# A change to a kernel

A Trainium2 kernel in Tile for eight cores. Each change is traced through the code before it is run; then its result is given, and at the end why.

## The inputs

From the reference program:

~~~python
kernel_name = 'mk_xattn_ffn_d1_seqx_r4_ec5ece'
~~~

The reference program's inputs, by name, type and shape, before any split over the cores:

~~~text
x: bfloat16 [8, 512, 256]
ctx_1024: bfloat16 [8, 1601, 256]
L0_xattn_Wq: bfloat16 [256, 256]
L0_xattn_bq: bfloat16 [256]
L0_xattn_Wk: bfloat16 [256, 256]
L0_xattn_bk: bfloat16 [256]
L0_xattn_Wv: bfloat16 [256, 256]
L0_xattn_bv: bfloat16 [256]
L0_xattn_Wo: bfloat16 [256, 256]
L0_xattn_bo: bfloat16 [256]
L0_ffn_w_gate: bfloat16 [704, 256]
L0_ffn_w_up: bfloat16 [704, 256]
L0_ffn_w_down: bfloat16 [256, 704]
~~~

## The kernel

This version passes the check below. Lines that stand in the diff are not repeated here, as marked.

~~~python
# ... lines 1 to 3 stand in the diff
F32 = mybir.dt.float32
BF = mybir.dt.bfloat16
I32 = mybir.dt.int32
ALU = mybir.AluOpType
ACTF = mybir.ActivationFunctionType
AX = mybir.AxisListType
ALL = ("core_a", "core_b", "hbm")
B, S, D, SK, H, HD, FI = 8, 512, 256, 1601, 16, 16, 704
NT = 13
HORD = (0, 2, 4, 6, 1, 3, 5, 7)
GROUPS = [list(range(8))]
BIG = float(2**22)
SHRINK = 1.0 + 2.0**-20
def input_shard_spec():
    return {
        "x": (ALL, None, None),
        "ctx_1024": (ALL, None, None),
        "L0_ffn_w_gate": (ALL, None),
        "L0_ffn_w_up": (ALL, None),
        "L0_ffn_w_down": (ALL, None),
# ... lines 24 to 171 stand in the diff
        with tc.collective(replica_groups=GROUPS, shared_outs=[wall[:]], sems=1) as cc:
            inc = cc.remote_dma_broadcast_einops(wall[:], wq_s[:], remote_sem=cc.sems[0], repeat="R p f -> S p R f")
            cc.wait_inc(cc.sems[0], inc, acquire=[wall[:]])
        wd = dp.tile([3, 8, 128, 176], BF, name="wd")
# ... lines 176 to 339 stand in the diff
~~~

## The check

Each version is built for the chip and then run in the instruction-level simulator with its race detector on. The run must end, and the outputs must be finite and agree with the reference within bounds. A version can fail by a data race, a semaphore race, a deadlock, NaN or inf, wrong values, a read of memory that it has not written, or a refusal by the build. The simulator fills memory that was never written with NaN and refuses most reads of bytes that still belong to an earlier tile. Tile gives a tile its slot at its first write; tiles of one tag take their slots in the order in which the code first writes them, while other ready work may be reordered; a deadlock over slots is found when the kernel is built.

## Change 1, to the kernel above

~~~diff
--- before.py
+++ after.py
@@ -1,3 +1,4 @@
+from contextlib import ExitStack
 import concourse.bass as bass
 from concourse import mybir
 from concourse.masks import make_identity
@@ -24,148 +25,191 @@
     }
 def kernel(tc, ins, outs):
     nc = tc.nc
+    ET = mybir.EngineType
+    with tc.sbuf_pool(name="const", bufs=1) as cp, tc.sbuf_pool(
+        name="work", bufs=3
+    ) as wp, tc.sbuf_pool(name="pt", bufs=5) as ptp, tc.psum_pool(
+        name="psM", bufs=1
+    ) as psM, tc.tile_pool(
+        name="dr", bufs=1, space=bass.MemoryType.DRAM
+    ) as dp:
+        with tc.manual_schedule(engines={ET.PE, ET.Activation, ET.DVE, ET.Pool}):
+            _kernel(tc, nc, ins, outs, cp, wp, ptp, psM, dp)
+def _kernel(tc, nc, ins, outs, cp, wp, ptp, psM, dp):
     x_d, ctx_d, out_d = ins["x"], ins["ctx_1024"], outs[0]
     V, A, G, T = nc.vector, nc.scalar, nc.gpsimd, nc.tensor
-    with tc.sbuf_pool(name="const", bufs=1) as cp, tc.sbuf_pool(
-        name="work", bufs=2
-    ) as wp, tc.sbuf_pool(name="pt", bufs=6) as ptp, tc.psum_pool(
-        name="psS", bufs=2
-    ) as psS, tc.psum_pool(name="psM", bufs=1) as psM, tc.tile_pool(
-        name="dr", bufs=1, space=bass.MemoryType.DRAM
-    ) as dp:
-        xs = cp.tile([128, 4, D], BF, name="xs")
-        nc.sync.dma_start(out=xs[:], in_=x_d[0].rearrange("(t p) d -> p t d", p=128))
-        wnat = {}
-        for i, k in enumerate(("Wq", "Wk", "Wv", "Wo")):
-            w = cp.tile([128, 2, D], BF, name="n" + k)
-            A.dma_start(out=w[:], in_=ins["L0_xattn_" + k][:, :].rearrange("(b p) d -> p b d", p=128))
-            wnat[k] = w
-        cx = cp.tile([128, 12, D], BF, name="cx")
-        cxl = cp.tile([65, D], BF, name="cxl")
-        csrc = ctx_d[0, 0:1536].rearrange("(p t) d -> p t d", t=12)
-        for i in range(3):
-            nc.sync.dma_start(out=cx[:, 4 * i : 4 * i + 4], in_=csrc[:, 4 * i : 4 * i + 4])
-        nc.sync.dma_start(out=cxl[:], in_=ctx_d[0, 1536:1601])
-        bcol = cp.tile([128, 4, 2], BF, name="bcol")
-        for i, k in enumerate(("bq", "bk", "bv")):
-            A.dma_start(out=bcol[:, i], in_=ins["L0_xattn_" + k][:].rearrange("(b p) -> p b", p=128), allow_slow_non_contiguous=True)
-        bo_b = cp.tile([128, D], BF, name="bo_b")
-        A.dma_start(out=bo_b[:], in_=ins["L0_xattn_bo"][:].unsqueeze(0).to_broadcast([128, D]))
-        wsh = cp.tile([128, 3, 11, 16], BF, name="wsh")
-        for i, k in enumerate(("w_gate", "w_up", "w_down")):
-            A.dma_start(
-                out=wsh[:, i],
-                in_=ins["L0_ffn_" + k][:, :].flatten().rearrange("(p n c) -> p n c", p=128, c=16),
+    xs = cp.tile([128, 4, D], BF, name="xs")
+    xsrc = x_d[0].rearrange("(t p) d -> p t d", p=128)
+    wnat = {k: cp.tile([128, 2, D], BF, name="n" + k) for k in ("Wq", "Wk", "Wv", "Wo")}
+    cx = cp.tile([128, 12, D], BF, name="cx")
+    cxl = cp.tile([65, D], BF, name="cxl")
+    csrc = ctx_d[0, 0:1536].rearrange("(p t) d -> p t d", t=12)
+    bcol = cp.tile([128, 4, 2], BF, name="bcol")
+    bo_b = cp.tile([128, D], BF, name="bo_b")
+    wsh = cp.tile([128, 3, 11, 16], BF, name="wsh")
+    def wload(eng, k):
+        eng.dma_start(out=wnat[k][:], in_=ins["L0_xattn_" + k][:, :].rearrange("(b p) d -> p b d", p=128))
+    def bload(i, k):
+        nc.sync.dma_start(
+            out=bcol[:, i], in_=ins["L0_xattn_" + k][:].rearrange("(b p) -> p b", p=128), allow_slow_non_contiguous=True
+        )
+    nc.sync.dma_start(out=xs[:, 0:2], in_=xsrc[:, 0:2])
+    wload(A, "Wq")
+    nc.sync.dma_start(out=cx[:, 0:4], in_=csrc[:, 0:4])
+    wload(A, "Wk")
+    bload(0, "bq")
+    bload(1, "bk")
+    wload(nc.sync, "Wv")
+    nc.sync.dma_start(out=cx[:, 4:8], in_=csrc[:, 4:8])
+    nc.sync.dma_start(out=cx[:, 8:12], in_=csrc[:, 8:12])
+    nc.sync.dma_start(out=cxl[:], in_=ctx_d[0, 1536:1601])
+    nc.sync.dma_start(out=xs[:, 2:4], in_=xsrc[:, 2:4])
+    for i, k in enumerate(("w_gate", "w_up", "w_down")):
+        nc.sync.dma_start(
+            out=wsh[:, i], in_=ins["L0_ffn_" + k][:, :].flatten().rearrange("(p n c) -> p n c", p=128, c=16)
+        )
+    wload(nc.sync, "Wo")
+    bload(2, "bv")
+    nc.sync.dma_start(out=bo_b[:], in_=ins["L0_xattn_bo"][:].unsqueeze(0).to_broadcast([128, D]))
+    warm = cp.tile([128, 1], F32, name="warm")
+    mhalf = cp.tile([128, 4], F32, name="mhalf")
+    G.memset(mhalf[:], -0.5)
+    A.activation(out=warm[:], in_=mhalf[:, 0:1], func=ACTF.Exp)
+    ident = cp.tile([128, 128], BF, name="ident")
+    make_identity(nc, ident[:])
+    pi = cp.tile([128, 1], I32, name="pi")
+    G.iota(pi[:], pattern=[[0, 1]], base=0, channel_multiplier=1)
+    vaug = cp.tile([128, NT, H, HD + 1], BF, name="vaug")
+    G.memset(vaug[:, :, :, HD : HD + 1], 1.0)
+    V.tensor_scalar(out=pi[:], in0=pi[:], scalar1=16, scalar2=4, op0=ALU.bitwise_and, op1=ALU.logical_shift_right)
+    msk = cp.tile([128, 2], F32, name="msk")
+    V.tensor_copy(out=msk[:, 1:2], in_=pi[:])
+    V.tensor_scalar(out=msk[:, 0:1], in0=msk[:, 1:2], scalar1=-1.0, scalar2=1.0, op0=ALU.mult, op1=ALU.add)
+    bcf = cp.tile([128, 2, 2], F32, name="bcf")
+    bqm = cp.tile([128, 2, 2], F32, name="bqm")
+    def rstd(mv, n):
+        ve = wp.tile([128, 2], F32, name="ve", tag="ve")
+        r = wp.tile([128, 2], F32, name="rs", tag="rs")
+        G.tensor_scalar(out=ve[:, :n], in0=mv[:, :n, 1], scalar1=1e-5, scalar2=1.0, op0=ALU.add, op1=ALU.mult)
+        G.tensor_tensor(out=r[:, :n], in0=ve[:, :n], in1=mhalf[:, :n], op=ALU.pow)
+        return r
+    xn = cp.tile([128, 4, D], BF, name="xn")
+    def ln1(t0):
+        st = wp.tile([128, 2, 6], F32, name="st", tag="st")
+        mv = wp.tile([128, 2, 2], F32, name="mv", tag="mv")
+        for t in range(2):
+            V.bn_stats(out=st[:, t], in_=xs[:, t0 + t])
+        for t in range(2):
+            V.bn_aggr(out=mv[:, t], in_=st[:, t])
+        r1 = rstd(mv, 2)
+        yield
+        for t in range(2):
+            V.tensor_scalar(
+                out=xn[:, t0 + t], in0=xs[:, t0 + t], scalar1=mv[:, t, 0:1], scalar2=r1[:, t : t + 1], op0=ALU.subtract, op1=ALU.mult
             )
-        ident = cp.tile([128, 128], BF, name="ident")
-        make_identity(nc, ident[:])
-        pi = cp.tile([128, 1], I32, name="pi")
-        G.iota(pi[:], pattern=[[0, 1]], base=0, channel_multiplier=1)
-        V.tensor_scalar(out=pi[:], in0=pi[:], scalar1=16, scalar2=4, op0=ALU.bitwise_and, op1=ALU.logical_shift_right)
-        msk = cp.tile([128, 2], F32, name="msk")
-        V.tensor_copy(out=msk[:, 1:2], in_=pi[:])
-        V.tensor_scalar(out=msk[:, 0:1], in0=msk[:, 1:2], scalar1=-1.0, scalar2=1.0, op0=ALU.mult, op1=ALU.add)
-        bcf = cp.tile([128, 3, 2], F32, name="bcf")
-        V.tensor_copy(out=bcf[:], in_=bcol[:, 0:3])
-        mhalf = cp.tile([128, 4], F32, name="mhalf")
-        G.memset(mhalf[:], -0.5)
-        vaug = cp.tile([128, NT, H, HD + 1], BF, name="vaug")
-        G.memset(vaug[:], 1.0)
-        def rstd(mv, n):
-            ve = wp.tile([128, 4], F32, name="ve", tag="ve")
-            r = wp.tile([128, 4], F32, name="rs", tag="rs")
-            G.tensor_scalar(out=ve[:, :n], in0=mv[:, :n, 1], scalar1=1e-5, scalar2=1.0, op0=ALU.add, op1=ALU.mult)
-            G.tensor_tensor(out=r[:, :n], in0=ve[:, :n], in1=mhalf[:, :n], op=ALU.pow)
-            return r
-        st = wp.tile([128, 4, 6], F32, name="st", tag="st")
-        mv = wp.tile([128, 4, 2], F32, name="mv", tag="mv")
-        for t in range(4):
-            V.bn_stats(out=st[:, t], in_=xs[:, t])
-            V.bn_aggr(out=mv[:, t], in_=st[:, t])
-        r1 = rstd(mv, 4)
-        xn = cp.tile([128, 4, D], BF, name="xn")
-        for t in range(4):
-            V.tensor_scalar(out=xn[:, t], in0=xs[:, t], scalar1=mv[:, t, 0:1], scalar2=r1[:, t : t + 1], op0=ALU.subtract, op1=ALU.mult)
-        wT = {}
-        def wtrans(k):
-            ps = psS.tile([128, 2, 256], BF, name="wtp", tag="S")
-            w = cp.tile([128, 2, D], BF, name="T" + k)
-            for ki in range(2):
-                for ob in range(2):
-                    T.transpose(out=ps[:, ki, ob * 128 : ob * 128 + 128], in_=wnat[k][:, ob, ki * 128 : ki * 128 + 128], identity=ident[:])
-            V.tensor_copy(out=w[:], in_=ps[:])
-            wT[k] = w
-        wtrans("Wq")
-        xnT = cp.tile([128, 2, S], BF, name="xnT")
-        ps = psS.tile([128, 2, S], BF, name="xtp", tag="S")
-        for ki in range(2):
-            for t in range(4):
-                T.transpose(out=ps[:, ki, t * 128 : t * 128 + 128], in_=xn[:, t, ki * 128 : ki * 128 + 128], identity=ident[:])
-        V.tensor_copy(out=xnT[:], in_=ps[:])
-        qz = cp.tile([128, 2, 2, S], BF, name="qz")
-        ps = psS.tile([128, 2, S], F32, name="qps", tag="S")
-        for b in range(2):
-            for ki in range(2):
-                T.matmul(ps[:, b], lhsT=wT["Wq"][:, ki, b * 128 : b * 128 + 128], rhs=xnT[:, ki], start=ki == 0, stop=ki == 1)
-            for par in range(2):
-                V.tensor_scalar(out=qz[:, b, par], in0=ps[:, b], scalar1=bcf[:, 0, b : b + 1], scalar2=msk[:, par : par + 1], op0=ALU.add, op1=ALU.mult)
-        wtrans("Wk")
-        wtrans("Wv")
-        cT = cp.tile([128, 2, SK], BF, name="cT")
-        kT = cp.tile([128, 2, SK], BF, name="kT")
-        def ctx_chunk(c):
-            n = 512 if c < 3 else 65
-            o = c * 512
-            ps = psS.tile([128, 2, 512], BF, name="ctp", tag="S")
+    def act_copy(out, in_):
+        A.activation(out=out, in_=in_, func=ACTF.Copy)
+    def dve_copy(out, in_):
+        V.tensor_copy(out=out, in_=in_)
+    wT = {k: cp.tile([128, 2, D], BF, name="T" + k) for k in wnat}
+    xnT = cp.tile([128, 2, S], BF, name="xnT")
+    qz = cp.tile([128, 2, 2, S], BF, name="qz")
+    cT = cp.tile([128, 2, SK], BF, name="cT")
+    kT = cp.tile([128, 2, SK], BF, name="kT")
+    def m_tile(shape, dt, name):
+        return psM.tile(shape, dt, name=name, tag="m")
+    def wtrans(k, pt, copy):
+        ps = pt([128, 2, 256], BF, "wtp")
+        for ki in range(2):
+            for ob in range(2):
+                T.transpose(out=ps[:, ki, ob * 128 : ob * 128 + 128], in_=wnat[k][:, ob, ki * 128 : ki * 128 + 128], identity=ident[:])
+        copy(wT[k][:], ps[:])
+    def xtrans(t0, pt, copy):
+        ps = pt([128, 2, 256], BF, "xtp")
+        for ki in range(2):
+            for t in range(2):
+                T.transpose(out=ps[:, ki, t * 128 : t * 128 + 128], in_=xn[:, t0 + t, ki * 128 : ki * 128 + 128], identity=ident[:])
+        copy(xnT[:, :, t0 * 128 : t0 * 128 + 256], ps[:])
+    def qproj(b, q0, pt, split):
+        ps = pt([128, 256], F32, "qps")
+        for ki in range(2):
+            T.matmul(ps[:], lhsT=wT["Wq"][:, ki, b * 128 : b * 128 + 128], rhs=xnT[:, ki, q0 : q0 + 256], start=ki == 0, stop=ki == 1)
+        V.tensor_scalar(out=qz[:, b, 0, q0 : q0 + 256], in0=ps[:], scalar1=bcf[:, 0, b : b + 1], scalar2=msk[:, 0:1], op0=ALU.add, op1=ALU.mult)
+        if split:
+            A.activation(out=qz[:, b, 1, q0 : q0 + 256], in_=ps[:], func=ACTF.Identity, scale=msk[:, 1:2], bias=bqm[:, b, 1:2])
+        else:
+            V.tensor_scalar(out=qz[:, b, 1, q0 : q0 + 256], in0=ps[:], scalar1=bcf[:, 0, b : b + 1], scalar2=msk[:, 1:2], op0=ALU.add, op1=ALU.mult)
+    def ctrans(c, pt, copies):
+        n = 512 if c < 3 else 65
+        o = c * 512
+        ps = pt([128, 2, 512], BF, "ctp")
+        for ki in range(2):
             for j in range(4 if c < 3 else 1):
                 src = cx[:, 4 * c + j] if c < 3 else cxl[:]
                 m = 128 if c < 3 else 65
-                for ki in range(2):
-                    T.transpose(out=ps[:, ki, j * 128 : j * 128 + m], in_=src[:, ki * 128 : ki * 128 + 128], identity=ident[:m, :m])
-            V.tensor_copy(out=cT[:, :, o : o + n], in_=ps[:, :, :n])
-            ps = psS.tile([128, 2, 512], F32, name="kps", tag="S")
-            for b in range(2):
-                for ki in range(2):
-                    T.matmul(ps[:, b, :n], lhsT=wT["Wk"][:, ki, b * 128 : b * 128 + 128], rhs=cT[:, ki, o : o + n], start=ki == 0, stop=ki == 1)
-                V.tensor_scalar(out=kT[:, b, o : o + n], in0=ps[:, b, :n], scalar1=bcf[:, 1, b : b + 1], scalar2=None, op0=ALU.add)
-            for j in range(0, 4 if c < 3 else 1, 2):
-                ps = psS.tile([128, 2, H, HD], F32, name="vps", tag="S")
-                nj = 2 if c < 3 else 1
-                m = 128 if c < 3 else 65
-                for jj in range(nj):
-                    kk = o + (j + jj) * 128
-                    for ki in range(2):
-                        T.matmul(ps[:m, jj], lhsT=cT[:, ki, kk : kk + m], rhs=wT["Wv"][:, ki], start=ki == 0, stop=ki == 1)
-                t0 = 4 * c + j
-                V.tensor_copy(out=vaug[:m, t0 : t0 + nj, :, :HD], in_=ps[:m, :nj])
-        for c in range(4):
-            ctx_chunk(c)
-        wtrans("Wo")
-        ps = psM.tile([128, D], F32, name="crow", tag="m")
-        for ki in range(2):
-            T.matmul(ps[:], lhsT=bcol[:, 2, ki : ki + 1].to_broadcast([128, 128]), rhs=wT["Wo"][:, ki], start=ki == 0, stop=ki == 1)
-        crow = cp.tile([128, D], F32, name="crow_sb")
-        V.tensor_tensor(out=crow[:], in0=ps[:], in1=bo_b[:], op=ALU.add)
-        xr = cp.tile([128, 4, D], F32, name="xr")
-        for t in range(4):
-            G.tensor_tensor(out=xr[:, t], in0=xs[:, t], in1=crow[:], op=ALU.add)
-        def quant(src, dst, nb, floor, tag):
-            P = 128
-            am = wp.tile([P, nb], F32, name="am", tag="am" + tag)
-            sc = wp.tile([P, nb], F32, name="sc", tag="sc" + tag)
-            rs = wp.tile([P, nb], F32, name="rq", tag="rq" + tag)
-            t = wp.tile([P, nb, 16], F32, name="qt", tag="qt" + tag)
-            M = wp.tile([P, nb, 16], F32, name="qM", tag="qM" + tag)
-            V.tensor_reduce(out=am[:], in_=src, axis=AX.X, op=ALU.max, apply_absolute_value=True)
-            V.tensor_scalar(out=sc[:], in0=am[:], scalar1=1.0 / 6.0, scalar2=floor, op0=ALU.mult, op1=ALU.max)
-            V.tensor_scalar(out=rs[:], in0=sc[:], scalar1=SHRINK, scalar2=None, op0=ALU.mult)
-            V.reciprocal(out=rs[:], in_=rs[:])
-            V.tensor_tensor(out=t[:], in0=src, in1=rs[:].unsqueeze(2).to_broadcast([P, nb, 16]), op=ALU.mult)
-            V.tensor_scalar(out=M[:].bitcast(I32), in0=t[:].bitcast(I32), scalar1=0x7FFFFFFF, scalar2=None, op0=ALU.bitwise_and)
-            V.tensor_scalar(out=M[:], in0=M[:], scalar1=1.0, scalar2=BIG, op0=ALU.max, op1=ALU.mult)
-            V.tensor_tensor(out=t[:], in0=t[:], in1=M[:], op=ALU.add)
-            V.tensor_tensor(out=t[:], in0=t[:], in1=M[:], op=ALU.subtract)
-            V.tensor_tensor(out=dst, in0=t[:], in1=sc[:].unsqueeze(2).to_broadcast([P, nb, 16]), op=ALU.mult)
+                T.transpose(out=ps[:, ki, j * 128 : j * 128 + m], in_=src[:, ki * 128 : ki * 128 + 128], identity=ident[:m, :m])
+        if len(copies) == 1:
+            copies[0](cT[:, :, o : o + n], ps[:, :, :n])
+        else:
+            for ki in range(2):
+                copies[ki](cT[:, ki, o : o + n], ps[:, ki, :n])
+    def kproj(c, b, pt, act):
+        n = 512 if c < 3 else 65
+        o = c * 512
+        ps = pt([128, 512], F32, "kps")
+        for ki in range(2):
+            T.matmul(ps[:, :n], lhsT=wT["Wk"][:, ki, b * 128 : b * 128 + 128], rhs=cT[:, ki, o : o + n], start=ki == 0, stop=ki == 1)
+        if act:
+            A.activation(out=kT[:, b, o : o + n], in_=ps[:, :n], func=ACTF.Identity, bias=bcf[:, 1, b : b + 1])
+        else:
+            V.tensor_scalar(out=kT[:, b, o : o + n], in0=ps[:, :n], scalar1=bcf[:, 1, b : b + 1], scalar2=None, op0=ALU.add)
+    def vproj(t0, pt, copy):
+        nj, m = (2, 128) if t0 < 12 else (1, 65)
+        ps = pt([128, 2, H, HD], F32, "vps")
+        for j in range(nj):
+            kk = (t0 + j) * 128
+            for ki in range(2):
+                T.matmul(ps[:m, j], lhsT=cT[:, ki, kk : kk + m], rhs=wT["Wv"][:, ki], start=ki == 0, stop=ki == 1)
+        copy(vaug[:m, t0 : t0 + nj, :, :HD], ps[:m, :nj])
+    with tc.psum_pool(name="psP", bufs=6) as psP:
+        def p_tile(shape, dt, name):
+            return psP.tile(shape, dt, name=name, tag="p")
+        ln = ln1(0)
+        next(ln)
+        wtrans("Wq", p_tile, act_copy)
+        wtrans("Wk", p_tile, act_copy)
+        ctrans(0, p_tile, (act_copy, dve_copy))
+        for _ in ln:
+            pass
+        xtrans(0, p_tile, dve_copy)
+        V.tensor_copy(out=bcf[:], in_=bcol[:, 0:2])
+        V.tensor_tensor(out=bqm[:], in0=bcf[:, 0].unsqueeze(2).to_broadcast([128, 2, 2]), in1=msk[:].unsqueeze(1).to_broadcast([128, 2, 2]), op=ALU.mult)
+        kproj(0, 0, p_tile, True)
+        wtrans("Wv", p_tile, act_copy)
+        qproj(0, 0, p_tile, True)
+    def quant(src, dst, nb, floor, tag, last=False):
+        P = 128
+        am = wp.tile([P, nb], F32, name="am", tag="am" + tag)
+        sc = wp.tile([P, nb], F32, name="sc", tag="sc" + tag)
+        rs = wp.tile([P, nb], F32, name="rq", tag="rq" + tag)
+        t = wp.tile([P, nb, 16], F32, name="qt", tag="qt" + tag)
+        M = wp.tile([P, nb, 16], F32, name="qM", tag="qM" + tag)
+        V.tensor_reduce(out=am[:], in_=src, axis=AX.X, op=ALU.max, apply_absolute_value=True)
+        V.tensor_scalar(out=sc[:], in0=am[:], scalar1=1.0 / 6.0, scalar2=floor, op0=ALU.mult, op1=ALU.max)
+        V.tensor_scalar(out=rs[:], in0=sc[:], scalar1=SHRINK, scalar2=None, op0=ALU.mult)
+        V.reciprocal(out=rs[:], in_=rs[:])
+        V.tensor_tensor(out=t[:], in0=src, in1=rs[:].unsqueeze(2).to_broadcast([P, nb, 16]), op=ALU.mult)
+        V.tensor_scalar(out=M[:].bitcast(I32), in0=t[:].bitcast(I32), scalar1=0x7FFFFFFF, scalar2=None, op0=ALU.bitwise_and)
+        V.tensor_scalar(out=M[:], in0=M[:], scalar1=1.0, scalar2=BIG, op0=ALU.max, op1=ALU.mult)
+        E = V if last else G
+        E.tensor_tensor(out=t[:], in0=t[:], in1=M[:], op=ALU.add)
+        E.tensor_tensor(out=t[:], in0=t[:], in1=M[:], op=ALU.subtract)
+        E.tensor_tensor(out=dst, in0=t[:], in1=sc[:].unsqueeze(2).to_broadcast([P, nb, 16]), op=ALU.mult)
+    gT = cp.tile([128, 2, 2, FI], BF, name="gT")
+    dT = cp.tile([128, 6, D], BF, name="dT")
+    gn = [cp.tile([128, 6, D], BF, name="gn%d" % k) for k in range(2)]
+    dn = cp.tile([128, 2, FI], BF, name="dn")
+    def weights_gather():
         wq_s = cp.tile([128, 528], BF, name="wq_s")
         quant(wsh[:].rearrange("p k n c -> p (k n) c"), wq_s[:].rearrange("p (n c) -> p n c", c=16), 33, 1e-12, "w")
         wall = cp.tile([128, 8, 528], BF, name="wall")
@@ -176,164 +220,270 @@
         for k in range(3):
             nc.sync.dma_start(out=wd[k].rearrange("r p f -> p r f"), in_=wall[:, :, k * 176 : k * 176 + 176])
         wfl = wd[:].rearrange("k r p f -> k (r p f)")
-        gT = cp.tile([128, 2, 2, FI], BF, name="gT")
-        dT = cp.tile([128, 6, D], BF, name="dT")
         for k in range(2):
-            gn = cp.tile([128, 6, D], BF, name="gn%d" % k)
             gsrc = wfl[k].rearrange("(o d) -> o d", d=D)
-            nc.sync.dma_start(out=gn[:, 0:5], in_=gsrc[0:640].rearrange("(t p) d -> p t d", p=128))
-            nc.sync.dma_start(out=gn[0:64, 5], in_=gsrc[640:704])
+            nc.sync.dma_start(out=gn[k][:, 0:5], in_=gsrc[0:640].rearrange("(t p) d -> p t d", p=128))
+            nc.sync.dma_start(out=gn[k][0:64, 5], in_=gsrc[640:704])
+        nc.sync.dma_start(out=dn[:], in_=wfl[2].rearrange("(b p i) -> p b i", b=2, p=128))
+    def gtrans(k, ki):
+        ps = m_tile([128, 768], BF, "gtp")
+        for t in range(6):
+            m = 128 if t < 5 else 64
+            T.transpose(out=ps[:, t * 128 : t * 128 + m], in_=gn[k][:m, t, ki * 128 : ki * 128 + 128], identity=ident[:m, :m])
+        V.tensor_copy(out=gT[:, ki, k], in_=ps[:, :FI])
+    def dtrans(hh):
+        ps = m_tile([128, 3, D], BF, "dtp")
+        for t in range(3):
+            m = 128 if hh * 3 + t < 5 else 64
+            for b in range(2):
+                T.transpose(out=ps[:m, t, b * 128 : b * 128 + 128], in_=dn[:, b, (hh * 3 + t) * 128 : (hh * 3 + t) * 128 + m], identity=ident[:])
+        if hh == 0:
+            V.tensor_copy(out=dT[:, 0:3], in_=ps[:])
+        else:
+            V.tensor_copy(out=dT[:, 3:5], in_=ps[:, 0:2])
+            V.tensor_copy(out=dT[:64, 5], in_=ps[:64, 2])
+    crow = cp.tile([128, D], F32, name="crow_sb")
+    xr = cp.tile([128, 4, D], F32, name="xr")
+    def const_row():
+        ps = m_tile([128, D], F32, "crow")
+        for ki in range(2):
+            T.matmul(ps[:], lhsT=bcol[:, 2, ki : ki + 1].to_broadcast([128, 128]), rhs=wT["Wo"][:, ki], start=ki == 0, stop=ki == 1)
+        V.tensor_tensor(out=crow[:], in0=ps[:], in1=bo_b[:], op=ALU.add)
+        for t in range(4):
+            G.tensor_tensor(out=xr[:, t], in0=xs[:, t], in1=crow[:], op=ALU.add)
+    def rest():
+        mt, dc = m_tile, dve_copy
+        vproj(0, mt, dc)
+        yield
+        vproj(2, mt, dc)
+        yield
+        for c in (1, 2, 3):
+            ctrans(c, mt, (dc,))
+            yield
+            kproj(c, 0, mt, False)
+            yield
+            vproj(4 * c, mt, dc)
+            yield
+            if c < 3:
+                vproj(4 * c + 2, mt, dc)
+                yield
+        qproj(1, 0, mt, False)
+        yield
+        for c in range(4):
+            kproj(c, 1, mt, False)
+            yield
+        weights_gather()
+        yield
+        yield
+        ln = ln1(2)
+        next(ln)
+        yield
+        yield
+        for _ in ln:
+            pass
+        xtrans(2, mt, dc)
+        yield
+        qproj(0, 256, mt, False)
+        yield
+        qproj(1, 256, mt, False)
+        yield
+        wtrans("Wo", mt, dc)
+        yield
+        const_row()
+        yield
+        for k in range(2):
             for ki in range(2):
-                ps = psM.tile([128, 768], BF, name="gtp", tag="m")
-                for t in range(6):
-                    m = 128 if t < 5 else 64
-                    T.transpose(out=ps[:, t * 128 : t * 128 + m], in_=gn[:m, t, ki * 128 : ki * 128 + 128], identity=ident[:m, :m])
-                V.tensor_copy(out=gT[:, ki, k], in_=ps[:, :FI])
-        dn = cp.tile([128, 2, FI], BF, name="dn")
-        nc.sync.dma_start(out=dn[:], in_=wfl[2].rearrange("(b p i) -> p b i", b=2, p=128))
+                gtrans(k, ki)
+                yield
         for hh in range(2):
-            ps = psM.tile([128, 3, D], BF, name="dtp", tag="m")
-            for t in range(3):
-                m = 128 if hh * 3 + t < 5 else 64
-                for b in range(2):
-                    T.transpose(out=ps[:m, t, b * 128 : b * 128 + 128], in_=dn[:, b, (hh * 3 + t) * 128 : (hh * 3 + t) * 128 + m], identity=ident[:])
-            if hh == 0:
-                V.tensor_copy(out=dT[:, 0:3], in_=ps[:])
-            else:
-                V.tensor_copy(out=dT[:, 3:5], in_=ps[:, 0:2])
-                V.tensor_copy(out=dT[:64, 5], in_=ps[:64, 2])
-        def attention(q0, n, O):
-            nq = n // 128
-            per = 512 // n
-            acc = None
-            pending = []
-            def flush():
-                nonlocal acc
-                b, blocks, pt, rows = pending.pop(0)
-                for bi, (h, ts) in enumerate(blocks):
-                    for ti, t in enumerate(ts):
-                        for qt in range(nq):
-                            first = state["first"]
-                            state["first"] = False
-                            T.matmul(
-                                acc[:, qt, h],
-                                lhsT=pt[:rows, bi, ti * n + qt * 128 : ti * n + qt * 128 + 128],
-                                rhs=vaug[:rows, t, b * 8 + h],
-                                start=first,
-                                stop=t == 12,
-                                skip_group_check=True,
-                            )
-            state = {}
-            for b in range(2):
-                groups = []
-                cur = []
-                for hs in (HORD[:4], HORD[4:]):
-                    for t0 in range(0, 12, per):
-                        for h in hs:
-                            cur.append((h, list(range(t0, t0 + per))))
-                            if len(cur) == 3:
-                                groups.append((cur, 128))
-                                cur = []
-                assert not cur
-                tl = [(h, [12]) for h in HORD]
-                groups += [(tl[0:3], 65), (tl[3:6], 65), (tl[6:8], 65)]
-                state["first"] = True
-                acc = psM.tile([128, nq, 8, HD + 1], F32, name="acc", tag="acc")
-                for blocks, rows in groups:
-                    sp = psS.tile([128, 3, 512], F32, name="S", tag="S")
-                    pt = ptp.tile([128, 3, 512], BF, name="P", tag="P")
-                    w = n * len(blocks[0][1])
-                    for bi, (h, ts) in enumerate(blocks):
-                        r = 32 * (h // 2)
-                        for ti, t in enumerate(ts):
-                            T.matmul(
-                                sp[:rows, bi, ti * n : ti * n + n],
-                                lhsT=kT[r : r + 32, b, t * 128 : t * 128 + rows],
-                                rhs=qz[r : r + 32, b, h % 2, q0 : q0 + n],
-                                start=True,
-                                stop=True,
-                                tile_position=(r, 0),
-                            )
-                    nb = len(blocks)
-                    A.activation(out=pt[:rows, :nb, :w], in_=sp[:rows, :nb, :w], func=ACTF.Exp, scale=0.25)
-                    if pending:
-                        flush()
-                    pending.append((b, blocks, pt, rows))
-                flush()
-                rec = wp.tile([128, nq, 8], F32, name="rec", tag="rec")
-                V.reciprocal(out=rec[:], in_=acc[:, :, :, HD])
-                V.tensor_tensor(
-                    out=O[:, :, b * 128 : b * 128 + 128].rearrange("p q (h d) -> p q h d", d=HD),
-                    in0=acc[:, :, :, :HD],
-                    in1=rec[:].unsqueeze(3).to_broadcast([128, nq, 8, HD]),
-                    op=ALU.mult,
-                )
-        def ffn(qt, O, last):
-            def pm(shape, dt, name):
-                if last:
-                    return psS.tile(shape, dt, name=name, tag="S")
-                return psM.tile(shape, dt, name=name, tag="m")
-            def transp(src, nblk, name):
-                ps = pm([128, nblk, 128], BF, name + "p")
-                o = wp.tile([128, nblk, 128], BF, name=name, tag=name)
-                for i in range(nblk):
-                    w = min(128, src.shape[1] - i * 128)
-                    T.transpose(out=ps[:w, i], in_=src[:, i * 128 : i * 128 + w], identity=ident[:])
-                    if w < 128:
-                        V.tensor_copy(out=o[:, :i], in_=ps[:, :i])
-                        V.tensor_copy(out=o[:w, i], in_=ps[:w, i])
-                        return o
-                V.tensor_copy(out=o[:], in_=ps[:])
-                return o
-            oT = transp(O, 2, "oT")
-            ps = pm([128, D], F32, "aps")
-            for ki in range(2):
-                T.matmul(ps[:], lhsT=oT[:, ki], rhs=wT["Wo"][:, ki], start=ki == 0, stop=ki == 1)
-            x2 = wp.tile([128, D], F32, name="x2", tag="x2")
-            V.tensor_tensor(out=x2[:], in0=ps[:], in1=xr[:, qt], op=ALU.add)
-            st = wp.tile([128, 6], F32, name="st2", tag="st2")
-            mv = wp.tile([128, 1, 2], F32, name="mv2", tag="mv2")
-            V.bn_stats(out=st[:], in_=x2[:])
-            V.bn_aggr(out=mv[:, 0], in_=st[:])
-            r = rstd(mv, 1)
-            xm = wp.tile([128, 16, 16], F32, name="xm", tag="xm")
-            V.tensor_scalar(out=xm[:].rearrange("p a b -> p (a b)"), in0=x2[:], scalar1=mv[:, 0, 0:1], scalar2=r[:, 0:1], op0=ALU.subtract, op1=ALU.mult)
-            xq = wp.tile([128, D], BF, name="xq", tag="xq")
-            quant(xm[:], xq[:].rearrange("p (a b) -> p a b", b=16), 16, 1e-12, "x")
-            xT = transp(xq, 2, "xT")
-            hq = wp.tile([128, FI], BF, name="hq", tag="hq")
-            npc = 2 if last else 4
-            cw = FI // npc
-            for c in range(npc):
-                if last:
-                    ps = psS.tile([128, 2, 512], F32, name="gu", tag="S")
-                else:
-                    ps = psM.tile([128, 2, 256], F32, name="gu", tag="m")
+            dtrans(hh)
+            yield
+    def ffn(qt, O, last, psS):
+        def pm(shape, dt, name):
+            if last:
+                return psS.tile(shape, dt, name=name, tag="S")
+            return m_tile(shape, dt, name)
+        def transp(src, nblk, name):
+            ps = pm([128, nblk, 128], BF, name + "p")
+            o = wp.tile([128, nblk, 128], BF, name=name, tag=name)
+            for i in range(nblk):
+                w = min(128, src.shape[1] - i * 128)
+                T.transpose(out=ps[:w, i], in_=src[:, i * 128 : i * 128 + w], identity=ident[:])
+                if w < 128:
+                    V.tensor_copy(out=o[:, :i], in_=ps[:, :i])
+                    V.tensor_copy(out=o[:w, i], in_=ps[:w, i])
+                    return o
+            V.tensor_copy(out=o[:], in_=ps[:])
+            return o
+        oT = transp(O, 2, "oT")
+        yield
+        ps = pm([128, D], F32, "aps")
+        for ki in range(2):
+            T.matmul(ps[:], lhsT=oT[:, ki], rhs=wT["Wo"][:, ki], start=ki == 0, stop=ki == 1)
+        x2 = wp.tile([128, D], F32, name="x2", tag="x2")
+        V.tensor_tensor(out=x2[:], in0=ps[:], in1=xr[:, qt], op=ALU.add)
+        st = wp.tile([128, 6], F32, name="st2", tag="st2")
+        mv = wp.tile([128, 1, 2], F32, name="mv2", tag="mv2")
+        V.bn_stats(out=st[:], in_=x2[:])
+        V.bn_aggr(out=mv[:, 0], in_=st[:])
+        r = rstd(mv, 1)
+        yield
+        xm = wp.tile([128, 16, 16], F32, name="xm", tag="xm")
+        V.tensor_scalar(out=xm[:].rearrange("p a b -> p (a b)"), in0=x2[:], scalar1=mv[:, 0, 0:1], scalar2=r[:, 0:1], op0=ALU.subtract, op1=ALU.mult)
+        xq = wp.tile([128, D], BF, name="xq", tag="xq")
+        quant(xm[:], xq[:].rearrange("p (a b) -> p a b", b=16), 16, 1e-12, "x", last)
+        yield
+        yield
+        xT = transp(xq, 2, "xT")
+        yield
+        hq = wp.tile([128, FI], BF, name="hq", tag="hq")
+        cw = FI // 4
+        for hh in range(2):
+            h2 = wp.tile([128, 22, 16], F32, name="h2", tag="h2")
+            h2f = h2[:].rearrange("p a b -> p (a b)")
+            for j in range(2):
+                c = 2 * hh + j
+                ps = pm([128, 2, 256], F32, "gu")
                 for k in range(2):
                     for ki in range(2):
-                        T.matmul(ps[:, k, :cw], lhsT=xT[:, ki], rhs=gT[:, ki, k, c * cw : c * cw + cw], start=ki == 0 and (last or k == 0), stop=ki == 1, skip_group_check=True)
+                        T.matmul(ps[:, k, :cw], lhsT=xT[:, ki], rhs=gT[:, ki, k, c * cw : c * cw + cw], start=ki == 0 and k == 0, stop=ki == 1, skip_group_check=True)
                 th = wp.tile([128, cw], F32, name="th", tag="th")
-                h2 = wp.tile([128, cw // 16, 16], F32, name="h2", tag="h2")
-                h2f = h2[:].rearrange("p a b -> p (a b)")
                 A.activation(out=th[:], in_=ps[:, 0, :cw], func=ACTF.Tanh, scale=0.5)
                 V.scalar_tensor_tensor(out=th[:], in0=th[:], scalar=1.0, in1=ps[:, 0, :cw], op0=ALU.add, op1=ALU.mult)
-                V.tensor_tensor(out=h2f, in0=th[:], in1=ps[:, 1, :cw], op=ALU.mult)
-                quant(h2[:], hq[:, c * cw : c * cw + cw].rearrange("p (a b) -> p a b", b=16), cw // 16, 2e-12, "h")
-            hT = transp(hq, 6, "hT")
-            ps = pm([128, D], F32, "dps")
-            for t in range(6):
-                m = 128 if t < 5 else 64
-                T.matmul(ps[:], lhsT=hT[:m, t], rhs=dT[:m, t], start=t == 0, stop=t == 5)
-            y = wp.tile([128, D], BF, name="y", tag="y")
-            V.scalar_tensor_tensor(out=y[:], in0=ps[:], scalar=0.5, in1=x2[:], op0=ALU.mult, op1=ALU.add)
-            ev = cp.tile([128, 8, D], BF, name="every%d" % qt)
-            with tc.collective(replica_groups=GROUPS, shared_outs=[ev[:]], sems=1) as cc:
-                inc = cc.remote_dma_broadcast_einops(ev[:], y[:], remote_sem=cc.sems[0], repeat="R p f -> S p R f")
-                cc.wait_inc(cc.sems[0], inc, acquire=[ev[:]])
-            nc.sync.dma_start(out=out_d[:, qt * 128 : qt * 128 + 128, :].rearrange("r p d -> p r d"), in_=ev[:])
-        for q0, n in ((0, 256), (256, 128), (384, 128)):
-            O = wp.tile([128, n // 128, D], BF, name="O", tag="O")
-            attention(q0, n, O)
-            for i in range(n // 128):
-                qt = q0 // 128 + i
-                ffn(qt, O[:, i], qt == 3)
+                V.tensor_tensor(out=h2f[:, j * cw : j * cw + cw], in0=th[:], in1=ps[:, 1, :cw], op=ALU.mult)
+                if j == 1:
+                    quant(h2[:], hq[:, hh * 2 * cw : hh * 2 * cw + 2 * cw].rearrange("p (a b) -> p a b", b=16), 22, 2e-12, "h", last)
+                yield
+        yield
+        hT = transp(hq, 6, "hT")
+        yield
+        ps = pm([128, D], F32, "dps")
+        for t in range(6):
+            m = 128 if t < 5 else 64
+            T.matmul(ps[:], lhsT=hT[:m, t], rhs=dT[:m, t], start=t == 0, stop=t == 5)
+        y = wp.tile([128, D], BF, name="y", tag="y")
+        V.scalar_tensor_tensor(out=y[:], in0=ps[:], scalar=0.5, in1=x2[:], op0=ALU.mult, op1=ALU.add)
+        ev = cp.tile([128, 8, D], BF, name="every%d" % qt)
+        with tc.collective(replica_groups=GROUPS, shared_outs=[ev[:]], sems=1) as cc:
+            inc = cc.remote_dma_broadcast_einops(ev[:], y[:], remote_sem=cc.sems[0], repeat="R p f -> S p R f")
+            cc.wait_inc(cc.sems[0], inc, acquire=[ev[:]])
+        nc.sync.dma_start(out=out_d[:, qt * 128 : qt * 128 + 128, :].rearrange("r p d -> p r d"), in_=ev[:])
+    def make_groups():
+        out = []
+        for ci, (q0, n) in enumerate(((0, 256), (256, 128), (384, 128))):
+            per = 512 // n
+            for b in range(2):
+                banks = []
+                for c in range(3):
+                    for hs in (HORD[:4], HORD[4:]):
+                        for t0 in range(4 * c, 4 * c + 4, per):
+                            for h in hs:
+                                banks.append([(h, t0 + j, j * n) for j in range(per)])
+                gs = [(banks[i : i + 3], 128, 512) for i in range(0, len(banks), 3)]
+                tl = [[(2 * k, 12, 0), (2 * k + 1, 12, n)] for k in range(4)]
+                gs += [(tl[0:2], 65, 2 * n), (tl[2:4], 65, 2 * n)]
+                for i, g in enumerate(gs):
+                    out.append((ci, q0, n, b, i == 0, i == len(gs) - 1) + g)
+        return out
+    es = ExitStack()
+    psS = es.enter_context(tc.psum_pool(name="psS", bufs=2))
+    groups = make_groups()
+    pts = {}
+    Os = {}
+    acc = None
+    def emit_qk(i):
+        ci, q0, n, b, first, last, banks, rows, w = groups[i]
+        sp = psS.tile([128, 3, 512], F32, name="S", tag="S")
+        pt = ptp.tile([128, 3, 512], BF, name="P", tag="P")
+        for bi, bank in enumerate(banks):
+            for h, t, col in bank:
+                r = 32 * (h // 2)
+                T.matmul(
+                    sp[:rows, bi, col : col + n],
+                    lhsT=kT[r : r + 32, b, t * 128 : t * 128 + rows],
+                    rhs=qz[r : r + 32, b, h % 2, q0 : q0 + n],
+                    start=True,
+                    stop=True,
+                    tile_position=(r, 0),
+                    skip_group_check=True,
+                )
+        nb = len(banks)
+        A.activation(out=pt[:rows, :nb, :w], in_=sp[:rows, :nb, :w], func=ACTF.Exp, scale=0.25)
+        pts[i] = pt
+    def emit_av(i):
+        nonlocal acc
+        ci, q0, n, b, first, last, banks, rows, w = groups[i]
+        nq = n // 128
+        pt = pts.pop(i)
+        if first:
+            acc = psM.tile([128, nq, 8, HD + 1], F32, name="acc", tag="acc")
+        st = first
+        for bi, bank in enumerate(banks):
+            for h, t, col in bank:
+                for q in range(nq):
+                    T.matmul(
+                        acc[:, q, h],
+                        lhsT=pt[:rows, bi, col + q * 128 : col + q * 128 + 128],
+                        rhs=vaug[:rows, t, b * 8 + h],
+                        start=st,
+                        stop=t == 12,
+                        skip_group_check=True,
+                    )
+                    st = False
+        if last:
+            if b == 0:
+                Os[ci] = wp.tile([128, nq, D], BF, name="O", tag="O%d" % ci)
+            rec = wp.tile([128, nq, 8], F32, name="rec", tag="rec%d" % nq)
+            V.reciprocal(out=rec[:], in_=acc[:, :, :, HD])
+            V.tensor_tensor(
+                out=Os[ci][:, :, b * 128 : b * 128 + 128].rearrange("p q (h d) -> p q h d", d=HD),
+                in0=acc[:, :, :, :HD],
+                in1=rec[:].unsqueeze(3).to_broadcast([128, nq, 8, HD]),
+                op=ALU.mult,
+            )
+            return b == 1
+        return False
+    side = [rest()]
+    waiting = []
+    turn = 0
+    def run_side():
+        nonlocal turn
+        while side:
+            g = side[turn % len(side)]
+            try:
+                next(g)
+                turn += 1
+                return
+            except StopIteration:
+                side.remove(g)
+    def start_ffn(ci):
+        if ci == 0:
+            side.extend([ffn(0, Os[0][:, 0], False, psS), ffn(1, Os[0][:, 1], False, psS)])
+        elif ci == 1:
+            side.append(ffn(2, Os[1][:, 0], False, psS))
+    emit_qk(0)
+    emit_qk(1)
+    queue = [0, 1]
+    for i in range(2, len(groups) + 2):
+        if i < len(groups):
+            emit_qk(i)
+            queue.append(i)
+        k = 1 if len(queue) <= 3 else 2
+        if queue and groups[queue[0]][4] and queue[0] > 0 and len(queue) == 3 and i < len(groups):
+            k = 0
+        done = None
+        for _ in range(k):
+            if queue:
+                j = queue.pop(0)
+                if emit_av(j):
+                    done = groups[j][0]
+        run_side()
+        if done is not None:
+            start_ffn(done)
+    while queue:
+        emit_av(queue.pop(0))
+    while side:
+        run_side()
+    for _ in ffn(3, Os[2][:, 0], True, psS):
+        pass
+    es.close()
~~~

### Trace

1. Hunks in order.
 - Header: `ExitStack` is imported.
 - Pools: `work` goes to 3 bufs, `pt` to 5 and `psM` to 1, with PE, Activation, DVE and Pool under `tc.manual_schedule`.
 - Loads: `xs`, `wnat`, `cx`, `cxl`, `bcol`, `bo_b` and `wsh` are reordered over two queues.
 - Constants: the `vaug` memset is narrowed to column `HD`; `bcf` shrinks to two rows; `bqm` and `warm` are new.
 - Projections become helpers (`ctrans`, `kproj`, `vproj`, `qproj`), and a prologue uses `psP` with 6 bufs.
 - `quant` moves three ops to Pool unless `last`.
 - `rest()` and `ffn` become generators.
 - `make_groups`, `emit_qk`, `emit_av` and the driver loop replace `attention`; `psS` is opened late.

2. PSUM banks. `psM` has tags `m` and `acc`. Among the largest `m` tiles are `[128, 2, 512]` BF and `[128, 512]` F32, each 2048 bytes, one bank; none is larger. `acc` is 2·8·17·4 = 1088 bytes, one bank. `psP` has 6 bufs of at most 2048 bytes, 6 banks, and its `with` ends before `psS` opens. `psS` is 2 × (3·512·4 = 6144 bytes) = 6 banks. In both phases the total is 8, which is exactly the PSUM the Trainium skill gives. It fits.

3. Do tail banks mix row tiles? `tl = [[(2 * k, 12, 0), (2 * k + 1, 12, n)] ...]` with `r = 32 * (h // 2)` gives both heads of a bank r = 32k, one row tile. Ordinary banks hold one head. The skill's hazard of different row tiles writing one bank is therefore not met. Scores are single start/stop matmuls, so clearing another column's bits loses nothing. Closed.

4. Does `acc` accumulate properly? `st = first` is true only for the first matmul of the first group for each (ci, b). Its output has M = 128, so it clears the bank over all quadrants; later columns find the bit clear, overwrite, then add. The closing stop falls at t == 12, in the tail groups. Closed.

5. Operands of the new ops. `quant` on Pool touches `t`, `M`, `sc` and `dst`, all SBUF tiles (`wq_s`, `xq`, `hq`); no Pool instruction names PSUM. `A.activation(... scale=msk[:, 1:2], bias=bqm[:, b, 1:2])` uses F32 `[128,1]` operands, and both `msk` and `bqm` are written before `qproj(0, 0, p_tile, True)`. `bcf` now holds bq and bk only; row 2 of `bcol` is still loaded by `bload(2, "bv")` and read in `const_row`. Legal and written.

6. Who writes `vaug` now? The earlier code had `G.memset(vaug[:], 1.0)` over everything. The new line is `G.memset(vaug[:, :, :, HD : HD + 1], 1.0)`, so columns 0..15 are written only by `copy(vaug[:m, t0 : t0 + nj, :, :HD], ps[:m, :nj])` in `vproj`. The prologue calls `ln1`, `wtrans`, `ctrans(0)`, `xtrans(0)`, `kproj(0, 0)` and `qproj(0, 0)`. No `vproj` is among them. The first call is `vproj(0, mt, dc)` inside `rest()`, whose body starts at the first `next`.

7. Is that first `next` issued before the first read of `vaug`? `emit_qk(0)` and `emit_qk(1)` run with queue [0, 1]. At i = 2, `emit_qk(2)` runs and the queue is [0, 1, 2]. `k = 1 if len(queue) <= 3 else 2` gives 1. The hold needs `queue[0] > 0`, but queue[0] is 0, so k stays 1. `emit_av(0)` is then called, and only after it comes `run_side()`, the first step of `rest()`. Group 0 holds the first three banks of c = 0: heads 0, 2, 4 with t = 0, 1. Its matmuls take `rhs=vaug[:rows, t, b * 8 + h]`, 17 columns, of which 16 have no writer so far.

8. Could scheduling put `vproj(0)` ahead? PE and DVE are both in the manual set. Dependencies follow traced accesses: a read traced before a write makes the later copy wait for the read, not the reverse. Nothing orders the write first. `vaug` is the only tile of its name in `const`, the first pool opened, so no earlier tile supplies values in those bytes. The read meets unwritten memory.

9. Next trips. At i = 3, `emit_av(1)` takes banks 3, 4, 5: head 6 at t 0, 1, then heads 0 and 2 at t 2, 3. `vproj(2)` is side step 2, which runs after it. Unwritten again.

10. The same question for `kT`. The side step at trip i is i − 1. Steps: 1 `vproj(0)`, 2 `vproj(2)`, 3 `ctrans(1)`, 4 `kproj(1, 0)`. Each c gives 16 banks at n = 256, so group 5 holds bank 15 of c = 0 and banks 16, 17 of c = 1, t = 4, 5. `emit_qk(5)` is at i = 5, before step 4 of that trip, so columns 512..767 of `kT[:, 0]` are unwritten when read. A second instance of the same fault.

11. A late trip: n = 256 gives 18 groups per b, so `emit_qk(18)` with b = 1 comes at i = 18, before side step 17. It needs `kproj(0, 1)`, step 15, and `qproj(1, 0)`, step 14; both are done. The second head block is served in time, and the faults sit in the opening trips.

12. Does anything stop earlier? Slot counts: tag `m` is released by DVE instructions and tag `acc` by DVE copies that follow in program order, and `P` has 5 slots against a queue of at most 3 or 4 groups. No cycle shows. Lines 176 on are in the diff; the collective lines 172 to 174 are unchanged.

13. Weighing: on every schedule the first attention-value matmul reads 16 `vaug` columns that nothing has written. The simulator holds NaN there, so the fault could also be reported as NaN on the way, but the event itself is a read of never-written memory. It is met before the `kT` instance and before any output. The forecast is a failure by that read, with NaN as the rival name.

Verdict before the run: it reads memory that it has not written, or goes out of bounds (chance of passing: 4 in 100).

### Result

The version read memory that it had not written, or went out of bounds.

~~~text
concourse.bass_interp.WorkerFailure: Worker process crashed during simulation: 1 (exit code 1), 2 (exit code 1), 3 (exit code 1), 4 (exit code 1), 5 (exit code 1), 6 (exit code 1), 7 (exit code 1), 8 (exit code 1)
Worker 1 raised RuntimeError: Attempt to read data for sbuf tensor vaug_148 (id: 20) accessed memory that's partially uninitialized
(The other workers' errors are in this exception's `raised`, and on stderr.)
~~~

## Trying a fix

Steps 6 to 8 found this, and step 10 its `kT` twin. Worker 1's tensor `vaug_148` is the `vaug` of `emit_av(0)`, partially uninitialized because only column `HD` was set. The driver's side work starts one step late; one `run_side()` before the loop advances both producers.

~~~diff
--- before.py
+++ after.py
@@ -464,4 +464,5 @@
     emit_qk(0)
     emit_qk(1)
+    run_side()
     queue = [0, 1]
     for i in range(2, len(groups) + 2):
~~~

Before `emit_av(j)` there are now at least j + 1 side steps, before `emit_qk(i)` i - 1. That covers `vproj(0)`, `vproj(2)` and `vproj(4)` for groups 0, 1 and 5, and `kproj(1, 0)`, step 4, exactly for `emit_qk(5)`; later needs have slack. No tile is added, and slot order stays program order. The first crash may hide a fault in the collectives or the interleaved `ffn` steps, but a pass is more likely. Chance of passing: 84 in 100.

The patched version passed the check.

The pass confirms that one `run_side()` ahead of the loop cures both early reads; the patched version was not run on a chip. It changes only the place of the steps of `rest()`, each one trip earlier. The counts are exact, with no spare step, for `emit_av(0)`, `emit_av(1)` and `emit_qk(5)`, so a further `yield` ahead of those producers would bring the fault back. The message never showed the `kT` half.

## Why change 1 failed

Dependencies follow traced order, so a copy traced later cannot feed an earlier read; the rule rests on the order of the calls in the driver. The earlier kernel was protected by running every `ctx_chunk` before attention, for `vaug` and `kT` alike. Its `G.memset(vaug[:], 1.0)` alone would only have made such an early read of `vaug` take 1.0 in place of V, which is initialized but wrong. A chip would be harmed too (not run): the matmul would multiply the probabilities by leftover SBUF bytes instead of V.

The trace in hindsight. The forecast was right. Step 7 decided it, with step 6 supplying the missing writer; step 9's second case, t = 2, 3 ahead of `vproj(2)`, recounts correctly. One false step: step 1 says "`psM` to 1", as if altered, but `psM` had `bufs=1` before; only `work` (2 to 3) and `pt` (6 to 5) changed. Step 12 is inexact too: `acc` is released by `V.reciprocal` and the multiply after it, not by copies. Step 10's `kT` fault holds by count: before `emit_qk(5)` only 3 side steps have run and `kproj(1, 0)` is the fourth. The patched version lacks it, having run 4 by then. The result settles step 13's doubt: the report is the uninitialized read, not NaN.

To carry over. When producers move into a generator interleaved with their consumers, count the side steps issued before each consumer's first read, starting with the opening trips.
